# A change to a kernel

A Trainium2 kernel in Tile for eight cores. Each change is traced through the code before it is run; then its result is given, and at the end why.

## The inputs

From the reference program:

~~~python
kernel_name = 'mk_metaformer_d1_conv_nhwc256_r2_9c6d52'
~~~

The reference program's inputs, by name, type and shape, before any split over the cores:

~~~text
x: bfloat16 [1, 256, 64, 128]
L0_conv_protein_pair: bfloat16 [1, 256, 256, 64]
L0_conv_compound_pair: bfloat16 [1, 64, 64, 64]
L0_conv_z_mask: bfloat16 [1, 256, 64, 1]
L0_conv_ln_w: bfloat16 [128]
L0_conv_ln_b: bfloat16 [128]
L0_conv_lnc_w: bfloat16 [64]
L0_conv_lnc_b: bfloat16 [64]
L0_conv_gate_w: bfloat16 [128, 64]
L0_conv_gate_b: bfloat16 [64]
L0_conv_lin_w: bfloat16 [128, 64]
L0_conv_lin_b: bfloat16 [64]
L0_conv_eg_w: bfloat16 [128, 128]
L0_conv_eg_b: bfloat16 [128]
L0_conv_as_w: bfloat16 [64, 128]
L0_conv_as_b: bfloat16 [128]
L0_ffn_Wr: bfloat16 [128, 8]
L0_ffn_br: bfloat16 [8]
L0_ffn_ln_g: bfloat16 [8, 128]
L0_ffn_ln_b: bfloat16 [8, 128]
L0_ffn_W1: bfloat16 [8, 128, 512]
L0_ffn_b1: bfloat16 [8, 512]
L0_ffn_W2: bfloat16 [8, 512, 128]
L0_ffn_b2: bfloat16 [8, 128]
~~~

## The kernel

This version passes the check below.

~~~python
import concourse.bass as bass
import concourse.tile as tile
from concourse import mybir
from concourse.masks import make_identity
BF = mybir.dt.bfloat16
F32 = mybir.dt.float32
AF = mybir.ActivationFunctionType
OP = mybir.AluOpType
AX = mybir.AxisListType
CORES = ("core_a", "core_b", "hbm")
GROUPS = [list(range(8))]
I32 = mybir.dt.int32
C0 = 0.25
CAP = 64
def input_shard_spec():
    return {
        "x": (None, None, CORES, None),
        "L0_conv_z_mask": (None, None, CORES, None),
        "L0_conv_protein_pair": (None, None, None, CORES),
        "L0_conv_compound_pair": (None, None, None, CORES),
    }
def bc(ap, shape):
    return ap.to_broadcast(shape)
def kernel(tc, ins, outs):
    nc = tc.nc
    V, S, G, T, Y = nc.vector, nc.scalar, nc.gpsimd, nc.tensor, nc.sync
    out = outs[0]
    p = "L0_conv_"
    f = "L0_ffn_"
    ins = {k: v[tuple(slice(None) for _ in v.shape)] for k, v in ins.items()}
    x = ins["x"][0].rearrange("(h p) j d -> h p j d", p=128)
    with (
        tc.sbuf_pool(name="cst", bufs=1) as cst,
        tc.sbuf_pool(name="wk", bufs=2) as wk,
        tc.sbuf_pool(name="hb", bufs=3) as hb,
        tc.psum_pool(name="ps", bufs=2) as ps,
        tc.tile_pool(name="dr", bufs=1, space=bass.MemoryType.DRAM) as dr,
    ):
        xs = cst.tile([128, 2, 8, 128], BF, name="xs")
        pp = cst.tile([128, 2, 256, 8], BF, name="pp")
        w1r = cst.tile([128, 8, 512], BF, name="w1r")
        w2 = cst.tile([128, 8, 4, 128], BF, name="w2")
        vz = cst.tile([2, 128], BF, name="vz")
        wcat = cst.tile([128, 256], BF, name="wcat")
        bcat = cst.tile([1, 256], BF, name="bcat")
        msk = cst.tile([128, 2, 8], BF, name="msk")
        wr = cst.tile([128, 8], BF, name="wr")
        br = cst.tile([1, 8], BF, name="br")
        cp = cst.tile([64, 64, 8], BF, name="cp")
        vrow = cst.tile([18, 128], BF, name="vrow")
        asw = cst.tile([64, 128], BF, name="asw")
        asb = cst.tile([1, 128], BF, name="asb")
        b1 = cst.tile([1, 8, 512], BF, name="b1")
        b2d = cst.tile([128, 4, 128], BF, name="b2d")
        ident = cst.tile([128, 128], BF, name="ident")
        make_identity(nc, ident[:])
        G.dma_start(out=bcat[:, 0:64], in_=ins[p + "gate_b"].unsqueeze(0))
        G.dma_start(out=bcat[:, 64:192], in_=ins[p + "eg_b"].unsqueeze(0))
        G.dma_start(out=bcat[:, 192:256], in_=ins[p + "lin_b"].unsqueeze(0))
        G.dma_start(out=msk[:], in_=ins[p + "z_mask"][0].rearrange("(h p) j o -> p h (j o)", p=128))
        for h in range(2):
            Y.dma_start(out=xs[:, h], in_=x[h])
        S.dma_start(out=vz[0:1, :], in_=ins[p + "ln_w"].unsqueeze(0))
        S.dma_start(out=vz[1:2, :], in_=ins[p + "ln_b"].unsqueeze(0))
        S.dma_start(out=wcat[:, 0:64], in_=ins[p + "gate_w"])
        S.dma_start(out=wcat[:, 64:192], in_=ins[p + "eg_w"])
        S.dma_start(out=wcat[:, 192:256], in_=ins[p + "lin_w"])
        S.dma_start(out=wr[:], in_=ins[f + "Wr"])
        for h in range(2):
            Y.dma_start(out=pp[:, h], in_=ins[p + "protein_pair"][0, 128 * h:128 * h + 128])
        Y.dma_start(out=cp[:], in_=ins[p + "compound_pair"][0])
        Y.dma_start(out=w1r[:], in_=ins[f + "W1"].rearrange("e d h -> d e h"))
        Y.dma_start(out=w2[:].rearrange("k e c d -> k e (c d)"), in_=ins[f + "W2"].rearrange("e (k c) d -> k e (c d)", c=4))
        Y.dma_start(out=vrow[0:8, :], in_=ins[f + "ln_g"])
        Y.dma_start(out=vrow[8:16, :], in_=ins[f + "ln_b"])
        for k in range(2):
            Y.dma_start(out=vrow[16:17, 64 * k:64 * k + 64], in_=ins[p + "lnc_w"].unsqueeze(0))
            Y.dma_start(out=vrow[17:18, 64 * k:64 * k + 64], in_=ins[p + "lnc_b"].unsqueeze(0))
        Y.dma_start(out=asw[:], in_=ins[p + "as_w"])
        Y.dma_start(out=asb[:], in_=ins[p + "as_b"].unsqueeze(0))
        Y.dma_start(out=br[:], in_=ins[f + "br"].unsqueeze(0))
        Y.dma_start(out=b1[:].rearrange("p e h -> p (e h)"), in_=ins[f + "b1"].rearrange("e h -> (e h)").unsqueeze(0))
        S.preload_act_table(AF.Gelu)
        orow = cst.tile([1, 2, 128], BF, name="orow")
        V.memset(orow[:, 0], 1.0 / (128 * C0))
        V.memset(orow[:, 1], 1.0)
        c0 = cst.tile([128, 1], F32, name="c0")
        V.memset(c0[:], C0)
        ones = cst.tile([128, 128], BF, name="ones")
        G.memset(ones[:], 1.0)
        mh = cst.tile([128, 16], F32, name="mh")
        G.tensor_scalar(out=mh[:], in0=msk[:].rearrange("p h j -> p (h j)"), scalar1=0.5, scalar2=0.0, op0=OP.mult, op1=OP.add)
        mhx = cst.tile([128, 16, 64], BF, name="mhx")
        G.tensor_copy(out=mhx[:], in_=bc(mh[:].unsqueeze(2), [128, 16, 64]))
        G.memset(b2d[:], 0.0)
        for t in range(4):
            o = 64 * (t % 2) + 8 * t
            Y.dma_start(out=b2d[o:o + 8, t, :], in_=ins[f + "b2"])
        tag = cst.tile([128, 8, 8], I32, name="tag")
        G.iota(tag[:], pattern=[[0, 8], [-1, 8]], base=7, channel_multiplier=0)
        it = cst.tile([128, 64], F32, name="it")
        G.iota(it[:], pattern=[[1, 64]], base=-256, channel_multiplier=0, allow_small_or_imprecise_dtypes=True)
        islot = cst.tile([128, 64, 8], BF, name="islot")
        G.tensor_copy(out=islot[:], in_=bc(it[:].unsqueeze(2), [128, 64, 8]))
        pslot = cst.tile([128, 1], F32, name="pslot")
        for k in range(2):
            G.iota(pslot[64 * k:64 * k + 64, :], pattern=[[0, 1]], base=-256, channel_multiplier=1, allow_small_or_imprecise_dtypes=True)
        tri = cst.tile([128, 128], BF, name="tri")
        G.memset(tri[:], 1.0)
        G.affine_select(out=tri[:], in_=tri[:], pattern=[[1, 128]], compare_op=OP.is_gt, fill=0.0, base=0, channel_multiplier=-1)
        cpT = cst.tile([128, 4, 2, 64], BF, name="cpT")
        G.memset(cpT[:], 0.0)
        asd = cst.tile([128, 2, 128], BF, name="asd")
        G.memset(asd[:], 0.0)
        def tp_tile():
            return ps.tile([128, 1024], BF, tag="tp", name="tp")
        def tpf_tile():
            return ps.tile([128, 512], F32, tag="tp", name="tpf")
        def mm_tile():
            return ps.tile([128, 1024], F32, tag="mm", name="mm")
        def y_tile(dt=F32):
            return ps.tile([128, 512 if dt == F32 else 1024], dt, tag="y", name="y")
        def ln_chain(s, n, nt, specs, rs, nm):
            w = nt * len(specs)
            me, mo, qe, qo = s[:, :, 1], s[:, :, 4], s[:, :, 2], s[:, :, 5]
            d = wk.tile([128, nt], F32, tag=f"d{nt}", name="d")
            q = wk.tile([128, nt], F32, tag=f"q{nt}", name="q")
            v = wk.tile([128, w], F32, tag=f"v{w}", name="v")
            a = wk.tile([128, w], F32, tag=f"a{w}", name="a")
            L = []
            TT = lambda o, i0, i1, op: L.append(lambda: V.tensor_tensor(out=o, in0=i0, in1=i1, op=op))
            TS = lambda o, i0, s1, s2, op0, op1=OP.bypass: L.append(lambda: V.tensor_scalar(out=o, in0=i0, scalar1=s1, scalar2=s2, op0=op0, **({} if s2 is None else {"op1": op1})))
            ST = lambda o, i0, sc, i1, op0, op1: L.append(lambda: V.scalar_tensor_tensor(out=o, in0=i0, scalar=sc, in1=i1, op0=op0, op1=op1))
            TT(d[:], me, mo, OP.subtract)
            TT(q[:], qe, qo, OP.add)
            for k, (mul, eps) in enumerate(specs):
                sl = slice(nt * k, nt * k + nt)
                ST(v[:, sl], d[:], 0.25 * mul, d[:], OP.mult, OP.mult)
                TS(a[:, sl], q[:], mul / n, eps, OP.mult, OP.add)
            if nm is not None:
                TT(nm, me, mo, OP.add)
            TT(v[:], v[:], a[:], OP.add)
            if nm is not None:
                TS(nm, nm, -0.5, None, OP.mult)
            TS(rs.bitcast(I32), v[:].bitcast(I32), -0.5, float(0x5F3759DF), OP.mult, OP.add)
            TT(v[:], v[:], rs, OP.mult)
            ST(a[:], v[:], 0.5, rs, OP.mult, OP.mult)
            ST(rs, a[:], -1.5, rs, OP.add, OP.mult)
            ST(v[:], a[:], -1.5, v[:], OP.add, OP.mult)
            ST(a[:], v[:], 0.5, rs, OP.mult, OP.mult)
            ST(rs, a[:], -1.5, rs, OP.add, OP.mult)
            return L
        def run(*lists):
            lists = [list(l) for l in lists]
            while any(lists):
                for l in lists:
                    if l:
                        l.pop(0)()
        def fold_mat(eng, g, s, nm):
            mt = cst.tile([128, 128], BF, name=nm)
            eng.tensor_scalar(out=mt[:], in0=ident[:], scalar1=g, scalar2=s, op0=OP.mult, op1=OP.add)
            return mt
        st = cst.tile([128, 16, 6], F32, name="st")
        send1 = [cst.tile([128, 8, 8, 8], BF, name=f"send1_{h}") for h in range(2)]
        recv1 = [cst.tile([128, 8, 8, 8], BF, name=f"recv1_{h}") for h in range(2)]
        send2 = [cst.tile([128, 8, 8, 8], BF, name=f"send2_{h}") for h in range(2)]
        recv2 = [cst.tile([128, 8, 8, 8], BF, name=f"recv2_{h}") for h in range(2)]
        gm = cst.tile([128, 2, 8, 128], BF, name="gm")
        ppT = cst.tile([128, 8, 2, 256], BF, name="ppT")
        w1 = cst.tile([128, 8, 512], BF, name="w1")
        wz = cst.tile([128, 256], BF, name="wz")
        csb = cst.tile([128, 16], F32, name="csb")
        lgx = cst.tile([128, 2, 8, 8], F32, name="lgx")
        asbc = cst.tile([128, 128], BF, name="asbc")
        flat = lambda t: t[:].rearrange("p r a b -> p r (a b)")
        with (
            tc.collective(replica_groups=GROUPS, shared_outs=[t[:] for t in recv1 + recv2], sems=4) as cc,
            tc.manual_schedule(engines={mybir.EngineType.PE}),
        ):
            def send(k, dst, src):
                return cc.remote_dma_broadcast_einops(flat(dst), flat(src), remote_sem=cc.sems[k], rearrange="R p S f -> S p R f")
            vt = tp_tile()
            T.transpose(vt[:, 0:2], vz[:], ident[0:2, 0:2])
            vec = cst.tile([128, 2], F32, name="vecz")
            S.copy(out=vec[:], in_=vt[:, 0:2])
            sg = cst.tile([128, 2], F32, name="sgz")
            S.activation(out=sg[:, 0:1], in_=vec[:, 0:1], func=AF.Identity, scale=-1.0 / 128)
            S.activation(out=sg[:, 1:2], in_=vec[:, 1:2], func=AF.Identity, scale=1.0 / (128 * C0), bias=sg[:, 0:1])
            mz = cst.tile([128, 128], BF, name="mz")
            S.activation(out=mz[:], in_=ident[:], func=AF.Identity, scale=vec[:, 0:1], bias=sg[:, 1:2])
            rr, nms = [], []
            for h in range(2):
                for j in range(8):
                    V.bn_stats(out=st[:, h * 8 + j], in_=xs[:, h, j])
                nm = wk.tile([128, 8], F32, tag="nm8", name="nm")
                r = wk.tile([128, 8], F32, tag="r8", name="r")
                run(ln_chain(st[:, h * 8:h * 8 + 8], 128, 8, [(1.0 + 1e-5, 1e-11)], r[:], nm[:]))
                rr.append(r)
                nms.append(nm)
            xrs = []
            for h in range(2):
                xt = y_tile(BF)
                for j in range(8):
                    T.transpose(xt[:, 128 * j:128 * j + 128], xs[:, h, j], ident[:])
                xr = wk.tile([128, 1024], BF, tag="xr", name="xr")
                S.copy(out=xr[:], in_=xt[:])
                xrs.append(xr)
            m = mm_tile()
            T.matmul(m[:, 0:256], mz[:], wcat[:], start=True, stop=False)
            T.matmul(m[:, 0:256], orow[:, 0], bcat[:], start=False, stop=True)
            S.copy(out=wz[:], in_=m[:, 0:256])
            def pair_T(c):
                pt = y_tile(BF)
                ptv = pt[:].rearrange("p (c k i) -> p c k i", c=2, k=2)
                for k in range(2):
                    for kh in range(2):
                        for ih in range(2):
                            T.transpose(ptv[:, k, kh, 128 * ih:128 * ih + 128], pp[:, ih, 128 * kh:128 * kh + 128, c + k], ident[:])
                S.copy(out=ppT[:, c], in_=ptv[:, 0])
                V.tensor_copy(out=ppT[:, c + 1], in_=ptv[:, 1])
            pair_T(0)
            xTs = []
            def normalise(h):
                xh = wk.tile([128, 8, 128], BF, tag="xh", name="xh")
                for j in range(8):
                    (G if j in (2, 4, 7) else V).tensor_scalar(out=xh[:, j], in0=xs[:, h, j], scalar1=nms[h][:, j:j + 1], scalar2=rr[h][:, j:j + 1], op0=OP.add, op1=OP.mult)
                xt = tp_tile()
                xT = wk.tile([128, 1024], BF, tag="xT", name="xT")
                for j in range(8):
                    T.transpose(xt[:, 128 * j:128 * j + 128], xh[:, j], ident[:])
                S.activation(out=xT[:, 0:512], in_=xt[:, 0:512], func=AF.Identity, bias=c0[:], scale=1.0)
                V.tensor_scalar(out=xT[:, 512:1024], in0=xt[:, 512:1024], scalar1=C0, scalar2=None, op0=OP.add)
                xTs.append(xT)
            def gates_mm(h):
                ab = wk.tile([128, 8, 64], BF, tag="ab", name="ab")
                te = wk.tile([128, 8, 192], BF, tag="te", name="te")
                for q in range(2):
                    m = mm_tile()
                    mv = m[:].rearrange("p (t c) -> p t c", t=4)
                    for k in range(4):
                        j = 4 * q + k
                        T.matmul(mv[:, k], xTs[h][:, 128 * j:128 * j + 128], wz[:], start=True, stop=True)
                    js = slice(4 * q, 4 * q + 4)
                    S.activation(out=te[:, js], in_=mv[:, :, 0:192], func=AF.Tanh, scale=0.5)
                    V.scalar_tensor_tensor(out=ab[:, js], in0=te[:, js, 0:64], scalar=1.0, in1=mhx[:, 8 * h + 4 * q:8 * h + 4 * q + 4], op0=OP.add, op1=OP.mult)
                    V.tensor_tensor(out=send1[h][:, :, js, :].rearrange("p s j c -> p j s c"), in0=ab[:, js].rearrange("p j (s c) -> p j s c", s=8),
                                    in1=mv[:, :, 192:256].rearrange("p j (s c) -> p j s c", s=8), op=OP.mult)
                inc1.append(send(h, recv1[h], send1[h]))
                for j in range(8):
                    G.tensor_scalar(out=gm[:, h, j], in0=te[:, j, 64:192], scalar1=1.0, scalar2=mh[:, h * 8 + j:h * 8 + j + 1], op0=OP.add, op1=OP.mult)
            inc1 = []
            normalise(0)
            gates_mm(0)
            normalise(1)
            gates_mm(1)
            for h in range(2):
                cc.wait_inc(cc.sems[h], inc1[h], acquire=[recv1[h][:]])
            ct = y_tile(BF)
            for c in range(8):
                q, k = divmod(c, 2)
                T.transpose(ct[64 * k:64 * k + 64, 64 * q:64 * q + 64], cp[:, :, c], ident[0:64, 0:64])
            for k in range(2):
                V.tensor_copy(out=cpT[64 * k:64 * k + 64, :, k, :], in_=ct[64 * k:64 * k + 64, 0:256].rearrange("p (q j) -> p q j", q=4))
            for c in range(2, 8, 2):
                pair_T(c)
            vt = y_tile(BF)
            T.transpose(vt[:, 0:18], vrow[:], ident[0:18, 0:18])
            vec = cst.tile([128, 18], F32, name="vece")
            V.tensor_copy(out=vec[:], in_=vt[:, 0:18])
            sge = cst.tile([128, 8], F32, name="sge")
            se = cst.tile([128, 8], F32, name="se")
            V.tensor_scalar(out=sge[:], in0=vec[:, 0:8], scalar1=-1.0 / 128, scalar2=None, op0=OP.mult)
            V.scalar_tensor_tensor(out=se[:], in0=vec[:, 8:16], scalar=1.0 / (128 * C0), in1=sge[:], op0=OP.mult, op1=OP.add)
            mc = cst.tile([64, 128], BF, name="mc")
            lb = cst.tile([64, 128], BF, name="lb")
            for k in range(2):
                V.tensor_scalar(out=mc[:, 64 * k:64 * k + 64], in0=ident[0:64, 0:64], scalar1=-1.0 / 64, scalar2=vec[0:64, 16:17], op0=OP.add, op1=OP.mult)
            V.tensor_scalar(out=lb[:], in0=ones[0:64, :], scalar1=vec[0:64, 17:18], scalar2=None, op0=OP.mult)
            mes = [fold_mat(G, vec[:, e:e + 1], se[:, e:e + 1], f"me{e}") for e in range(8)]
            m = y_tile()
            for h in range(2):
                for j in range(8):
                    T.matmul(m[:, 64 * h + 8 * j:64 * h + 8 * j + 8], xrs[h][:, 128 * j:128 * j + 128], wr[:], start=True, stop=True)
            T.matmul(m[:, 128:136], ones[:], wr[:], start=True, stop=True)
            T.matmul(m[:, 136:144], orow[:, 1], br[:], start=True, stop=True)
            V.tensor_copy(out=lgx[:].rearrange("p h j e -> p (h j e)"), in_=m[:, 0:128])
            V.tensor_copy(out=csb[:], in_=m[:, 128:144])
            inc2 = []
            for ih in range(2):
                if ih == 1:
                    m = y_tile()
                    T.matmul(m[:, 0:128], mc[:], asw[:], start=True, stop=True)
                    T.matmul(m[:, 128:256], lb[:], asw[:], start=True, stop=False)
                    T.matmul(m[:, 128:256], orow[:, 1], asb[:], start=False, stop=True)
                    for k in range(2):
                        sl = slice(64 * k, 64 * k + 64)
                        S.copy(out=asd[sl, k], in_=m[sl, 0:128])
                    S.copy(out=asbc[:], in_=m[:, 128:256])
                at = tp_tile()
                for c in range(8):
                    q, k = divmod(c, 2)
                    T.transpose(at[64 * k:64 * k + 64, 128 * q:128 * q + 128],
                                recv1[ih][:, :, :, c].rearrange("p r j -> p (r j)"), ident[:])
                abT = wk.tile([128, 4, 128], BF, tag="abT", name="abT")
                S.copy(out=abT[:], in_=at[:, 0:512].rearrange("p (q i) -> p q i", q=4))
                bl = mm_tile()
                bv = bl[:, 0:512].rearrange("p (c j) -> p c j", c=8)
                for c in range(8):
                    for kh in range(2):
                        T.matmul(bv[:, c], ppT[:, c, kh, 128 * ih:128 * ih + 128],
                                 recv1[kh][:, :, :, c].rearrange("p r j -> p (r j)"), start=(c == 0 and kh == 0), stop=False, skip_group_check=True)
                for q in range(4):
                    last = T.matmul(bv[:, 2 * q:2 * q + 2], abT[:, q], cpT[:, q], start=False, stop=(q == 3), skip_group_check=True)
                src = bl[:, 0:512].rearrange("p (c r j) -> p r j c", c=8, r=8)
                V.tensor_copy(out=send2[ih][:, 0:4], in_=src[:, 0:4])
                S.copy(out=send2[ih][:, 4:8], in_=src[:, 4:8])
                inc2.append(send(2 + ih, recv2[ih], send2[ih]))
            for ih in range(2):
                cc.wait_inc(cc.sems[2 + ih], inc2[ih], acquire=[recv2[ih][:]])
        tt = cst.tile([128, 16, 128], F32, name="tt")
        xf = cst.tile([128, 16, 128], BF, name="xf")
        sel = cst.tile([128, 16, 8], BF, name="sel")
        pw = cst.tile([128, 4, 64], BF, name="pw")
        cmax = cst.tile([128, 4], BF, name="cmax")
        fin = cst.tile([128, 16, 128], BF, name="fin")
        st2 = cst.tile([128, 16, 6], F32, name="st2")
        st3 = cst.tile([128, 16, 6], F32, name="st3")
        rows = [dr.tile([64, 128], BF, name=f"rows{g}") for g in range(4)]
        xcs, pwts, mys = {}, {}, {}
        class unit:
            def __init__(self, t0, nt):
                self.t0, self.nt = t0, nt
                self.h, self.j0 = divmod(t0, 8)
                self.s2, self.s3 = st2[:, t0:t0 + nt], st3[:, t0:t0 + nt]
                w = lambda sh, tag, dt=F32: wk.tile([128] + sh, dt, tag=f"{tag}{nt}", name=tag)
                self.r, self.nm, self.r2, self.nr = w([nt], "r"), w([nt], "nm"), w([2 * nt], "r2"), w([nt], "nr")
                self.bl = w([nt, 64], "bl", BF)
                big = lambda t4, t8: wk.tile([128, nt, 128], BF, tag=t4 if nt == 4 else t8, name=t4)
                self.cu, self.cv, self.cT = big("cu4", "xh"), big("cv4", "xr"), big("cT4", "xT")
                self.lg, self.l2, self.mx, self.ms = w([nt, 8], "lg"), w([nt, 8], "l2"), w([nt, 8], "mx"), w([nt], "ms")
                self.ti = w([nt, 8], "ti", I32)
                self.m = {}
            def bn(self):
                return [lambda k=k: V.bn_stats(out=self.s2[:, k], in_=recv2[self.h][:, :, self.j0 + k, :]) for k in range(self.nt)]
            def c1(self):
                return ln_chain(self.s2, 64, self.nt, [(1.0, 1e-5)], self.r[:], None)
            def blc(self, k0, eng):
                (S.copy if eng is S else eng.tensor_copy)(out=self.bl[:, k0:k0 + 4].rearrange("p j (d c) -> p j d c", d=8),
                                                          in_=recv2[self.h][:, :, self.j0 + k0:self.j0 + k0 + 4, :].rearrange("p d j c -> p j d c"))
            def tr(self, k0):
                bt = tp_tile()
                for k in range(2):
                    T.transpose(bt[:, 128 * k:128 * k + 128], self.bl[:, k0 + 2 * k:k0 + 2 * k + 2].rearrange("p a b -> p (a b)"), ident[:])
                self.bT = wk.tile([128, 256], BF, tag="bT", name="bT")
                S.copy(out=self.bT[:], in_=bt[:, 0:256])
            def um(self, k0, ptile):
                m = self.m[k0] = ptile()
                for k in range(2):
                    T.matmul(m[:, 256 * k:256 * k + 256], self.bT[:, 128 * k:128 * k + 128], asd[:].rearrange("p a b -> p (a b)"), start=True, stop=True)
            def cus(self, k0):
                m = self.m[k0]
                return [lambda k=k: V.scalar_tensor_tensor(out=self.cu[:, k0 + k], in0=m[:, 128 * k:128 * k + 128], scalar=self.r[:, k0 + k:k0 + k + 1], in1=asbc[:], op0=OP.mult, op1=OP.add)
                        for k in range(4)]
            def cvs(self, k0, e0, e1):
                j = self.j0 + k0
                V.tensor_tensor(out=self.cv[:, k0:k0 + 4], in0=self.cu[:, k0:k0 + 4], in1=gm[:, self.h, j:j + 4], op=OP.mult)
                for k, eng in ((2, e1), (0, e0)):
                    eng.tensor_tensor(out=tt[:, self.t0 + k0 + k:self.t0 + k0 + k + 2], in0=self.cv[:, k0 + k:k0 + k + 2], in1=xs[:, self.h, j + k:j + k + 2], op=OP.add)
            def s3s(self, k0):
                return [lambda k=k: V.bn_stats(out=self.s3[:, k0 + k], in_=tt[:, self.t0 + k0 + k]) for k in range(4)]
            def c2(self):
                sh = [128, self.nt, 8]
                L = ln_chain(self.s3, 128, self.nt, [(1.0 + 1e-5, 1e-10), (1.0, 1e-5)], self.r2[:], self.nm[:])
                return L[:-2] + [lambda: V.tensor_tensor(out=self.l2[:], in0=bc(self.nm[:].unsqueeze(2), sh), in1=bc(csb[:, 0:8].unsqueeze(1), sh), op=OP.mult)] + L[-2:-1] + [
                    lambda: V.tensor_tensor(out=self.lg[:], in0=self.l2[:], in1=lgx[:, self.h, self.j0:self.j0 + self.nt], op=OP.add)] + L[-1:]
            def ct(self, k0, eng):
                ctp = tp_tile()
                for k in range(4):
                    T.transpose(ctp[:, 128 * k:128 * k + 128], self.cv[:, k0 + k], ident[:])
                (S.copy if eng is S else eng.tensor_copy)(out=self.cT[:, k0:k0 + 4], in_=ctp[:, 0:512].rearrange("p (k d) -> p k d", k=4))
            def mls(self, ptile):
                self.ml = ptile()
                for k in range(self.nt):
                    T.matmul(self.ml[:, 8 * k:8 * k + 8], self.cT[:, k], wr[:], start=True, stop=True)
            def nrs(self):
                V.tensor_tensor(out=self.nr[:], in0=self.nm[:], in1=self.r2[:, 0:self.nt], op=OP.mult)
            def xfs(self, engs):
                for k, eng in enumerate(engs):
                    o, i_ = xf[:, self.t0 + k], tt[:, self.t0 + k]
                    if eng is S:
                        S.activation(out=o, in_=i_, func=AF.Identity, scale=self.r2[:, k:k + 1], bias=self.nr[:, k:k + 1])
                    else:
                        eng.tensor_scalar(out=o, in0=i_, scalar1=self.nm[:, k:k + 1], scalar2=self.r2[:, k:k + 1], op0=OP.add, op1=OP.mult)
            def lgs(self):
                nt, lg, sh = self.nt, self.lg, [128, self.nt, 8]
                return [lambda: V.tensor_tensor(out=lg[:], in0=self.ml[:, 0:8 * nt].rearrange("p (j e) -> p j e", j=nt), in1=lg[:], op=OP.add),
                        lambda: V.tensor_tensor(out=lg[:], in0=lg[:], in1=bc(self.r2[:, nt:2 * nt].unsqueeze(2), sh), op=OP.mult),
                        lambda: V.tensor_tensor(out=lg[:], in0=lg[:], in1=bc(csb[:, 8:16].unsqueeze(1), sh), op=OP.add)]
            def top(self):
                nt, lg, ti, mx, sh = self.nt, self.lg, self.ti, self.mx, [128, self.nt, 8]
                lgi = lg[:].bitcast(I32)
                self.sl = sel[:, self.t0:self.t0 + nt]
                return [lambda: V.tensor_scalar(out=ti[:], in0=lgi, scalar1=31, scalar2=7, op0=OP.arith_shift_right, op1=OP.bitwise_and),
                        lambda: V.tensor_tensor(out=ti[:], in0=ti[:], in1=tag[:, 0:nt], op=OP.bitwise_xor),
                        lambda: V.scalar_tensor_tensor(out=lgi, in0=lgi, scalar=-8, in1=ti[:], op0=OP.bitwise_and, op1=OP.bitwise_or)] + [
                        lambda k=k: V.max(out=mx[:, k], in_=lg[:, k]) for k in range(nt)] + [
                        lambda: V.tensor_tensor(out=self.sl, in0=lg[:], in1=bc(mx[:, :, 1:2], sh), op=OP.is_ge)]
            def slots(self):
                nt, sl, g0, g1 = self.nt, self.sl, self.t0 // 4, (self.t0 + self.nt) // 4
                mp = tpf_tile()
                T.matmul(mp[:, 0:8 * nt], tri[:], sl.rearrange("p j e -> p (j e)"), start=True, stop=True)
                T.matmul(mp[:, 8 * nt:16 * nt], ones[:], sl.rearrange("p j e -> p (j e)"), start=True, stop=True)
                V.scalar_tensor_tensor(out=pw[:, g0:g1, 32:64], in0=sl.rearrange("p (g j) e -> p g (j e)", j=4), scalar=-256.0, in1=mp[:, 0:8 * nt].rearrange("p (g x) -> p g x", x=32), op0=OP.mult, op1=OP.add)
                return [lambda: V.tensor_reduce(out=cmax[:, g0:g0 + 1], in_=mp[:, 8 * nt:16 * nt], axis=AX.X, op=OP.max)]
            def weights(self):
                nt, sl, g0, g1, sh = self.nt, self.sl, self.t0 // 4, (self.t0 + self.nt) // 4, [128, self.nt, 8]
                return [lambda: V.tensor_tensor(out=self.ms[:], in0=self.mx[:, :, 0], in1=self.mx[:, :, 1], op=OP.add),
                        lambda: V.scalar_tensor_tensor(out=self.lg[:], in0=bc(self.ms[:].unsqueeze(2), sh), scalar=-0.5, in1=self.lg[:], op0=OP.mult, op1=OP.add)], [
                        lambda: S.activation(out=self.l2[:], in_=self.lg[:], func=AF.Tanh),
                        lambda: V.scalar_tensor_tensor(out=pw[:, g0:g1, 0:32], in0=self.l2[:].rearrange("p (g j) e -> p g (j e)", j=4), scalar=1.0, in1=sl.rearrange("p (g j) e -> p g (j e)", j=4), op0=OP.add, op1=OP.mult)]
        def onehots(g):
            xcs[g] = wk.tile([128, 8, 4, 64], BF, tag="xc", name="xc")
            pms = [wk.tile([128, 64, 8], BF, tag="pm", name="pm", bufs=4) for k in range(4)]
            return [lambda k=k: V.tensor_tensor(out=pms[k][:], in0=islot[:], in1=bc(pw[:, g, 32 + 8 * k:40 + 8 * k].unsqueeze(1), [128, 64, 8]), op=OP.is_equal) for k in range(4)], pms
        def gather(g, pms, k, m=None):
            m = tpf_tile()[:] if m is None else m
            T.matmul(m, xf[:, 4 * g + k], pms[k][:].rearrange("p s e -> p (s e)"), start=True, stop=True)
            o, i_ = xcs[g][:, :, k, :].rearrange("p e s -> p s e"), m.rearrange("p (s e) -> p s e", s=64)
            if k % 2 == 0:
                S.activation(out=o, in_=i_, func=AF.Identity, bias=c0[:], scale=1.0)
            else:
                V.tensor_scalar(out=o, in0=i_, scalar1=C0, scalar2=None, op0=OP.add)
        def back(g):
            wt = tp_tile()
            for k in range(2):
                T.transpose(wt[64 * k:64 * k + 64, 0:128], pw[:, g], ident[:])
            wgT = wk.tile([128, 128], BF, tag="wgT", name="wgT", bufs=3)
            V.tensor_copy(out=wgT[:], in_=wt[:, 0:128])
            Y.dma_start(out=rows[g][:], in_=wgT[0:64])
            pb = wk.tile([128, 4, 1024], BF, tag="pb", name="pb", bufs=1)
            rv_ = rows[g][:].rearrange("(w q r e) t -> r w q e t", w=2, q=2, r=2)
            for k in range(2):
                Y.dma_start(out=pb[64 * k:64 * k + 64], in_=bc(rv_[k].rearrange("w q e t -> (w q) (e t)").unsqueeze(0), [64, 4, 1024]))
            pwts[g] = wk.tile([128, 2, 8, 128], BF, tag="pwt", name="pwt"), wgT, pb
        def ways(g, engs):
            pwt, _, pb = pwts[g]
            pv = pwt[:].rearrange("p q e t -> p q (e t)")
            for k in range(2):
                V.tensor_scalar(out=pv[:, k], in0=pb[:, 2 + k], scalar1=pslot[:], scalar2=None, op0=OP.is_equal)
                engs[k].tensor_tensor(out=pv[:, k], in0=pv[:, k], in1=pb[:, k], op=OP.mult)
        steps = [(g, e) for g in range(4) for e in range(8)]
        hts, ysb = {}, {}
        def up(g, e):
            m = mm_tile()
            for c in range(4):
                T.matmul(m[:, 256 * c:256 * c + 256], w1[:, e, 128 * c:128 * c + 128], xcs[g][:, e].rearrange("p k s -> p (k s)"), start=True, stop=True)
            ht = hb.tile([128, 4, 256], BF, tag="ht", name="ht")
            hts[g, e] = ht
            S.activation(out=ht[:], in_=m[:].rearrange("p (c t) -> p c t", c=4), func=AF.Gelu)
        def down(g, e, y):
            ht = hts.pop((g, e))
            for q in range(2):
                o = y[:, 256 * (e % 2) + 128 * q:256 * (e % 2) + 128 * q + 128]
                for c in range(4):
                    T.matmul(o, ht[:, c, 128 * q:128 * q + 128], w2[:, e, c], start=(c == 0), stop=(c == 3))
        def combine(g, q0, nq, again):
            combine_mm(g, q0, nq, range(8), again)
            deliver(g, q0, nq, again)
        def combine_mm(g, q0, nq, es, again=False):
            pwt, wgT, _ = pwts[g]
            if es[0] == 0:
                mys[g, q0] = [tpf_tile() for r in range(2)]
            for e in es:
                for q in range(nq):
                    for r in range(2):
                        o = mys[g, q0][r][:, 128 * q:128 * q + 128]
                        sl = slice(64 * r, 64 * r + 64)
                        if e == 0 and not again:
                            T.matmul(o, wgT[sl], b2d[sl, 2 * (q0 + q) + r], start=(q == 0), stop=False, skip_group_check=True)
                        T.matmul(o, pwt[sl, q0 + q, e], ysb[g][sl, e, q0 + q], start=(again and e == 0 and q == 0), stop=(e == 7), skip_group_check=True)
        def deliver(g, q0, nq, again=False):
            nt = 2 * nq
            t0 = 4 * g + 2 * q0
            fv = fin[:, t0:t0 + nt]
            base = fv if again else tt[:, t0:t0 + nt]
            for r in range(2):
                V.scalar_tensor_tensor(out=fv.rearrange("p (q r) d -> p r q d", r=2)[:, r], in0=mys[g, 0][r][:, 128 * q0:128 * q0 + 128 * nq].rearrange("p (q d) -> p q d", q=nq), scalar=0.5,
                                       in1=base.rearrange("p (q r) d -> p r q d", r=2)[:, r], op0=OP.mult, op1=OP.add)
            every = wk.tile([128, 8, 128 * nt], BF, tag=f"every{nt}", name="every")
            with tc.collective(replica_groups=GROUPS, shared_outs=[every[:]], sems=1) as cc:
                (recv,) = cc.sems
                inc = cc.remote_dma_broadcast_einops(every[:], fv.rearrange("p j d -> p (j d)"), remote_sem=recv, repeat="R p f -> S p R f")
                cc.wait_inc(recv, inc, acquire=[every[:]])
            h, j0 = divmod(t0, 8)
            ov = out[0, 128 * h:128 * h + 128].rearrange("p (r j) d -> p r j d", r=8)
            Y.dma_start(out=ov[:, :, j0:j0 + nt, :], in_=every[:].rearrange("p r (j d) -> p r j d", j=nt))
        def fullest():
            call = wk.tile([128, 8, 2], BF, tag="call", name="call", bufs=1)
            cm = wk.tile([128, 2], BF, tag="cm", name="cm", bufs=1)
            V.tensor_reduce(out=cm[:], in_=bc(cmax[:, 0:3].unsqueeze(1), [128, 2, 3]), axis=AX.X, op=OP.max)
            with tc.collective(replica_groups=GROUPS, shared_outs=[call[:]], sems=1) as cc:
                (recv,) = cc.sems
                inc = cc.remote_dma_broadcast_einops(call[:], cm[:], remote_sem=recv, repeat="R p f -> S p R f")
                cc.wait_inc(recv, inc, acquire=[call[:]])
            return call
        def chip_max(call):
            big = wk.tile([128, 1], I32, tag="big", name="big", bufs=1)
            V.tensor_reduce(out=big[:], in_=call[:].rearrange("p r f -> p (r f)"), axis=AX.X, op=OP.max)
            return big
        def fold_w1(e):
            m = y_tile()
            T.matmul(m[:], mes[e][:], w1r[:, e], start=True, stop=False)
            T.matmul(m[:], orow[:, 0], b1[:, e], start=False, stop=True)
            S.copy(out=w1[:, e].rearrange("p (c k) -> p k c", c=4), in_=m[:].rearrange("p (k c) -> p k c", c=4))
        E = mybir.EngineType
        with tc.manual_schedule(engines={E.PE, E.DVE, E.Activation, E.Pool, E.SP}):
            u0, u1, u2 = unit(0, 4), unit(4, 4), unit(8, 8)
            with tc.issue_after(last.ins):
                for e in range(2):
                    fold_w1(e)
            u0.blc(0, G)
            u1.blc(0, G)
            run(u0.bn())
            run(u0.c1(), u1.bn())
            u0.tr(0)
            u0.um(0, mm_tile)
            run(u0.cus(0))
            u1.tr(0)
            u1.um(0, mm_tile)
            fold_w1(2)
            fold_w1(3)
            u0.cvs(0, V, G)
            u0.ct(0, S)
            u0.mls(tpf_tile)
            for e in range(4, 8):
                fold_w1(e)
            run(u0.s3s(0))
            run(u0.c2(), u1.c1())
            u0.nrs()
            u0.xfs([S] * 4)
            run(u0.lgs())
            run(u0.top(), u1.cus(0))
            cm = u0.slots()
            oh, pm = onehots(0)
            run(oh)
            gm0 = [mm_tile(), mm_tile()]
            u1.cvs(0, G, G)
            for k in range(4):
                gather(0, pm, k, gm0[k // 2][:, 512 * (k % 2):512 * (k % 2) + 512])
            u1.ct(0, V)
            wa0, wb0 = u0.weights()
            run(cm, wa0)
            st = {}
            def extra(n):
                if n == 0:
                    run(u1.s3s(0))
                    u2.blc(0, G)
                    u2.blc(4, G)
                    run(u1.c2(), u2.bn())
                    run(wb0)
                elif n == 1:
                    u1.mls(tpf_tile)
                    run(u1.lgs())
                    u1.xfs([G, V, G, V])
                    run(u1.top(), u2.c1())
                elif n == 2:
                    u2.tr(0)
                    st["wa"], st["wb"] = u1.weights()
                    run(st["wa"])
                elif n == 3:
                    cm = u1.slots()
                    oh, st[1] = onehots(1)
                    run(oh)
                    run(cm)
                    run(st["wb"])
                    back(0)
                elif n == 4:
                    for k in range(2):
                        gather(1, st[1], k)
                    u2.um(0, tpf_tile)
                elif n == 5:
                    for k in range(2, 4):
                        gather(1, st[1], k)
                    run(u2.cus(0))
                    u2.tr(4)
                elif n == 6:
                    u2.um(4, tpf_tile)
                    u2.cvs(0, G, G)
                    run(u2.cus(4))
                elif n == 7:
                    u2.cvs(4, G, V)
                    u2.ct(0, V)
                    run(u2.s3s(0))
                elif n == 8:
                    u2.ct(4, V)
                    run(u2.s3s(4))
                    run(u2.c2())
                elif n == 9:
                    u2.mls(tpf_tile)
                    u2.xfs([V, G] * 4)
                    run(u2.lgs())
                    run(u2.top())
                elif n == 10:
                    wa, st["wb"] = u2.weights()
                    run(wa)
                elif n == 11:
                    cm = u2.slots()
                    oh, st[2] = onehots(2)
                    run(oh)
                    run(cm)
                elif n == 12:
                    run(st["wb"])
                    for k in range(2):
                        gather(2, st[2], k)
                    ways(0, (V, V))
                    back(1)
                elif n == 13:
                    for k in range(2, 4):
                        gather(2, st[2], k)
                    st["call"] = fullest()
                elif n == 14:
                    combine(0, 0, 2, False)
                elif n == 15:
                    oh, st[3] = onehots(3)
                    run(oh)
                    ways(1, (V, V))
                    back(2)
                elif n == 17:
                    for k in range(2):
                        gather(3, st[3], k)
                elif n == 18:
                    for k in range(2, 4):
                        gather(3, st[3], k)
                    st["big"] = chip_max(st["call"])
                elif n == 20:
                    ways(2, (V, V))
                    back(3)
                elif n == 21:
                    combine(1, 0, 2, False)
                elif n == 24:
                    ways(3, (V, V))
                elif n == 26:
                    combine(2, 0, 2, False)
                elif n in (28, 30):
                    combine_mm(3, 0, 2, range(n - 28, n - 26))
            up(*steps[0])
            for n, (g, e) in enumerate(steps):
                if e == 0:
                    ysb[g] = wk.tile([128, 8, 2, 128], BF, tag="ysb", name="ysb")
                if n + 1 < len(steps):
                    up(*steps[n + 1])
                extra(n)
                if e % 2 == 0:
                    y = y_tile()
                down(g, e, y)
                if e % 2:
                    ev = ysb[g][:, e - 1:e + 1].rearrange("p e q d -> p (e q d)")
                    if n == 31:
                        S.copy(out=ev[:, 0:256], in_=y[:, 0:256])
                        V.tensor_copy(out=ev[:, 256:512], in_=y[:, 256:512])
                    elif g < 2:
                        S.copy(out=ev, in_=y[:])
                    else:
                        V.tensor_copy(out=ev, in_=y[:])
            combine_mm(3, 0, 2, range(4, 8))
            deliver(3, 0, 1)
            deliver(3, 1, 1)
            rv = nc.values_load(st["big"][0:1, 0:1], min_val=0, max_val=128)
        with tc.If(rv > CAP):
            V.tensor_scalar(out=islot[:], in0=islot[:], scalar1=64.0, scalar2=None, op0=OP.add)
            V.tensor_scalar(out=pslot[:], in0=pslot[:], scalar1=64.0, scalar2=None, op0=OP.add)
            for g in range(4):
                oh, pm = onehots(g)
                run(oh)
                for k in range(4):
                    gather(g, pm, k)
                back(g)
                ways(g, (V, V))
                ysb[g] = wk.tile([128, 8, 2, 128], BF, tag="ysb", name="ysb")
                for e in range(8):
                    if e % 2 == 0:
                        y = y_tile()
                    up(g, e)
                    down(g, e, y)
                    if e % 2:
                        S.copy(out=ysb[g][:, e - 1:e + 1].rearrange("p e q d -> p (e q d)"), in_=y[:])
                combine(g, 0, 2, True)
~~~

## The check

Each version is built for the chip and then run in the instruction-level simulator with its race detector on. The run must end, and the outputs must be finite and agree with the reference within bounds. A version can fail by a data race, a semaphore race, a deadlock, NaN or inf, wrong values, a read of memory that it has not written, or a refusal by the build. The simulator fills memory that was never written with NaN and refuses most reads of bytes that still belong to an earlier tile. Tile gives a tile its slot at its first write; tiles of one tag take their slots in the order in which the code first writes them, while other ready work may be reordered; a deadlock over slots is found when the kernel is built. The race detector takes semaphore waits and drains, with what follows from them, as order. Queue order serves between TensorE's matmuls and transposes, except in the row-tile case below; on another engine it does not order a compute instruction's write after an earlier compute instruction's read, whatever the distance. It also counts as data races, when nothing orders them, two engines on one PSUM bank and 32-partition quadrant, reads included; two matmuls from different row tiles of one tiling mode into one bank and quadrant; and two Pool instructions in which different Q7 cores both read or both write the same 16 partitions, the cores being counted from each operand's start partition. A wait on an engine's compute instruction covers its earlier compute instructions. Most reads of SBUF or PSUM bytes last written under another tensor's name are refused, padding included.

## Change 1, to the kernel above

~~~diff
--- before.py
+++ after.py
@@ -550,108 +550,63 @@
             u1.ct(0, V)
             wa0, wb0 = u0.weights()
             run(cm, wa0)
-            st = {}
-            def extra(n):
-                if n == 0:
-                    run(u1.s3s(0))
-                    u2.blc(0, G)
-                    u2.blc(4, G)
-                    run(u1.c2(), u2.bn())
-                    run(wb0)
-                elif n == 1:
-                    u1.mls(tpf_tile)
-                    run(u1.lgs())
-                    u1.xfs([G, V, G, V])
-                    run(u1.top(), u2.c1())
-                elif n == 2:
-                    u2.tr(0)
-                    st["wa"], st["wb"] = u1.weights()
-                    run(st["wa"])
-                elif n == 3:
-                    cm = u1.slots()
-                    oh, st[1] = onehots(1)
-                    run(oh)
-                    run(cm)
-                    run(st["wb"])
-                    back(0)
-                elif n == 4:
-                    for k in range(2):
-                        gather(1, st[1], k)
-                    u2.um(0, tpf_tile)
-                elif n == 5:
-                    for k in range(2, 4):
-                        gather(1, st[1], k)
-                    run(u2.cus(0))
-                    u2.tr(4)
-                elif n == 6:
-                    u2.um(4, tpf_tile)
-                    u2.cvs(0, G, G)
-                    run(u2.cus(4))
-                elif n == 7:
-                    u2.cvs(4, G, V)
-                    u2.ct(0, V)
-                    run(u2.s3s(0))
-                elif n == 8:
-                    u2.ct(4, V)
-                    run(u2.s3s(4))
-                    run(u2.c2())
-                elif n == 9:
-                    u2.mls(tpf_tile)
-                    u2.xfs([V, G] * 4)
-                    run(u2.lgs())
-                    run(u2.top())
-                elif n == 10:
-                    wa, st["wb"] = u2.weights()
-                    run(wa)
-                elif n == 11:
-                    cm = u2.slots()
-                    oh, st[2] = onehots(2)
-                    run(oh)
-                    run(cm)
-                elif n == 12:
-                    run(st["wb"])
-                    for k in range(2):
-                        gather(2, st[2], k)
-                    ways(0, (V, V))
-                    back(1)
-                elif n == 13:
-                    for k in range(2, 4):
-                        gather(2, st[2], k)
-                    st["call"] = fullest()
-                elif n == 14:
-                    combine(0, 0, 2, False)
-                elif n == 15:
-                    oh, st[3] = onehots(3)
-                    run(oh)
-                    ways(1, (V, V))
-                    back(2)
-                elif n == 17:
-                    for k in range(2):
-                        gather(3, st[3], k)
-                elif n == 18:
-                    for k in range(2, 4):
-                        gather(3, st[3], k)
-                    st["big"] = chip_max(st["call"])
-                elif n == 20:
-                    ways(2, (V, V))
-                    back(3)
-                elif n == 21:
-                    combine(1, 0, 2, False)
-                elif n == 24:
-                    ways(3, (V, V))
-                elif n == 26:
-                    combine(2, 0, 2, False)
-                elif n in (28, 30):
-                    combine_mm(3, 0, 2, range(n - 28, n - 26))
+        def chain_rest(u, xe, e2):
+            for k0 in range(0, u.nt, 4):
+                run(u.s3s(k0))
+            run(u.c2())
+            u.xfs(xe)
+        def route(u):
+            u.mls(tpf_tile)
+            run(u.lgs())
+            run(u.top())
+            cm = u.slots()
+            wa, wb = u.weights()
+            run(wa, cm)
+            run(wb)
+        def dispatch(g):
+            oh, pm = onehots(g)
+            for k in range(4):
+                oh[k]()
+                gather(g, pm, k)
+        chain_rest(u1, [G, V, G, V], None)
+        route(u1)
+        dispatch(1)
+        with tc.manual_schedule(engines={E.SP}):
+            run(wb0)
             up(*steps[0])
             for n, (g, e) in enumerate(steps):
                 if e == 0:
                     ysb[g] = wk.tile([128, 8, 2, 128], BF, tag="ysb", name="ysb")
+                if (g, e) == (0, 1):
+                    back(0)
+                    u2.blc(0, G)
+                    u2.blc(4, G)
+                    run(u2.bn())
+                    run(u2.c1())
+                    for k0 in (0, 4):
+                        u2.tr(k0)
+                        u2.um(k0, tpf_tile)
+                        run(u2.cus(k0))
+                        u2.cvs(k0, G, G)
+                        u2.ct(k0, V)
+                    chain_rest(u2, [V, G] * 4, None)
+                if (g, e) == (0, 5):
+                    route(u2)
+                if (g, e) in ((0, 6), (1, 6), (2, 2)):
+                    ways(g, (V, V))
+                    back(g + 1)
+                if (g, e) == (3, 0):
+                    ways(3, (V, V))
+                if (g, e) in ((1, 2), (2, 1)):
+                    dispatch(g + 1)
+                if (g, e) == (1, 4):
+                    call = fullest()
+                if (g, e) == (2, 4):
+                    big = chip_max(call)
+                if e % 2 == 0:
+                    y = y_tile()
                 if n + 1 < len(steps):
                     up(*steps[n + 1])
-                extra(n)
-                if e % 2 == 0:
-                    y = y_tile()
                 down(g, e, y)
                 if e % 2:
                     ev = ysb[g][:, e - 1:e + 1].rearrange("p e q d -> p (e q d)")
@@ -662,10 +617,13 @@
                         S.copy(out=ev, in_=y[:])
                     else:
                         V.tensor_copy(out=ev, in_=y[:])
-            combine_mm(3, 0, 2, range(4, 8))
+                if e == 1 and g > 0:
+                    combine(g - 1, 0, 2, False)
+                if g == 3 and e % 2:
+                    combine_mm(3, 0, 2, range(e - 1, e + 1))
             deliver(3, 0, 1)
             deliver(3, 1, 1)
-            rv = nc.values_load(st["big"][0:1, 0:1], min_val=0, max_val=128)
+            rv = nc.values_load(big[0:1, 0:1], min_val=0, max_val=128)
         with tc.If(rv > CAP):
             V.tensor_scalar(out=islot[:], in0=islot[:], scalar1=64.0, scalar2=None, op0=OP.add)
             V.tensor_scalar(out=pslot[:], in0=pslot[:], scalar1=64.0, scalar2=None, op0=OP.add)
~~~

### Trace

1. The hunks in order.
- Hunk 1, first part: `st` and `extra(n)` go. `chain_rest`, `route` and `dispatch` are defined at eight columns, which closes the five-engine `tc.manual_schedule` block after `run(cm, wa0)`. `chain_rest(u1)`, `route(u1)` and `dispatch(1)` then run outside any manual block.
- Hunk 1, second part: a new block `tc.manual_schedule(engines={E.SP})`, beside the old one and not inside it, holds the expert loop. It touches tags `tp`, `mm`, `y`, `xc`, `pm`, `wgT`, `pb`, `pwt`, `ysb`, `every4`, the collectives of `deliver` and `fullest`, and `y = y_tile()`, which moves above `up`.
- Hunk 2: `combine(g - 1, ...)` at `e == 1`, `combine_mm(3, ...)` after every odd `e` of g=3, and `big` in place of `st["big"]`.

2. Names. Is anything removed still read? `st["call"]` becomes `call`, set at (1,4) and read at (2,4). `big` is set at (2,4) and read by `values_load`. `wb0` comes from `wa0, wb0 = u0.weights()`. `E` is defined before the first block. The If body sets its own `oh`, `pm` and `y`. Closed.

3. Unit u1 after the split. The old block already ran `u1.c1()`, `u1.cus(0)`, `u1.cvs(0, G, G)` and `u1.ct(0, V)`. `chain_rest` runs `s3s(0)` on `tt[:, 4..7]`, which `cvs` wrote, then `c2` (r2, nm, l2, lg), then `xfs([G, V, G, V])`, which reads nm and r2. No entry is S, so `nr` is not needed. `route` goes `mls` (cT), `lgs`, `top`, `slots` (pw[:,1,32:64], cmax[:,1]), `weights` (pw[:,1,0:32]). Every read has an earlier writer under its own name.

4. Does `run(wa, cm)` followed by `run(wb)` break an order? `wa` rewrites `lg`, while `sel` was taken in `top` and `mx` before it. `wb` uses `l2` only after its last use in `c2`. Closed.

5. `dispatch(1)`: for k=0..3, `oh[k]()` then `gather`. Tag `pm` has bufs=4 and the slots come from `onehots(0)`, each freed by its `gather(0, k)` matmul, earlier in the code. Tag `tp` has two slots: k=0 is read by S, k=1 by V, and k=2 needs one of the two freed by its reader, which precedes it. `xcs[1]` takes the second `xc` slot. No cycle.

6. u2 at (0,1). `back(0)` needs pw[:,0] whole: columns 32:64 from `u0.slots()`, 0:32 from `run(wb0)` at the head of the block. Then `blc`, `bn`, `c1`; for k0=0 and 4: `tr` (a tp tile, bT), `um` (a tp tile), `cus`, `cvs`, `ct` (a tp tile). Each tp tile has its reader before the second one after it. `r`, written by `c1`, precedes `cus`. `cu`, `cv` and `cT` share tags xh, xr and xT with tiles of `normalise` and the first transposes, whose readers lie far earlier. `chain_rest(u2)` runs `s3s(0)`, `s3s(4)`, `c2` and eight `xfs`. `route(u2)` at (0,5) has `cT` complete and fills pw[:,2:4] and cmax[:,2]. The slice `cmax[:, 0:3]` in `fullest` at (1,4) is therefore written.

7. Tags across the loop, by trips.
- `xc`, two slots: `dispatch(2)` at (1,2) needs xcs[0] free; its last reader `up(0,7)` is issued at (0,6). `dispatch(3)` at (2,1) needs xcs[1] free; `up(1,7)` is issued at (1,6). `up(2,0)` at (1,7) and `up(3,0)` at (2,7) come after their dispatches.
- `pb`, one slot: back(0) at (0,1), ways(0) then back(1) at (0,6), ways(1) then back(2) at (1,6), ways(2) then back(3) at (2,2), ways(3) at (3,0). Strict alternation.
- `pwt`, two slots: ways(2) at (2,2) needs combine(0), at (1,1); ways(3) at (3,0) needs combine(1), at (2,1).
- `wgT`, three slots: back(3) at (2,2) needs combine(0). Good.
- `ysb`, two slots: the first write of ysb[2] at (2,1) needs combine(0); ysb[3] at (3,1) needs combine(1). In each trip the eviction comes before the new combine, and the freeing combine is a whole group earlier.

8. Does a combine lack input? combine(0) at (1,1): ysb[0] finished at (0,7), ways(0) at (0,6). combine(1) at (2,1): ways(1) at (1,6). combine(2) at (3,1): ways(2) at (2,2). For g=3, `range(e - 1, e + 1)` gives 0-1, 2-3, 4-5, 6-7; `es[0] == 0` only in the first, so `mys[3, 0]` is made once, and e=7 carries `stop`. It holds both `tp` slots from (3,1) to `deliver(3, 1, 1)`. Later tp users? Between (3,1) and that `deliver`, besides group 3's own `combine_mm` and `deliver` calls, only `up` (mm), `down` (y) and evictions remain. Closed.

9. PE is no longer in manual order. Can a start flag now land late? In `combine_mm` the only `start` is `start=(q == 0)` on the wgT matmul, the first write of each `mys` tile, and the slot is given at that write. The q=1 matmul has the same operands wgT and b2d, so it is not ready earlier. Within one set of columns the writes overlap and keep their order.

10. In `down`, a start at c=0 clears bits over the whole `y` bank, as the Trainium skill's PSUM page says. Could down(e+1) interleave with down(e)? That takes ht(e+1) ready while down(e) is partly issued and then preferred to older ready work. All eight matmuls of down(e) need one `ht` plus w2 and precede in the code, so they likely go first. This argument rests on that priority, so a small doubt stays.

11. Row tiles. `pwt[sl]` with sl=0:64 writes mys[0] and 64:128 writes mys[1]: two tiles, two banks. Interleaving cannot bring two row tiles into one bank, since reuse passes through the V read in `deliver`. The engine-to-engine bank conflicts are within tiles, where Tile places the waits. Closed.

12. Pool. The new order runs the same operands, all starting at partition 0 over 128 partitions, so each Q7 core stays on its own 16. Closed.

13. SP in code order: back(0), back(1), out of combine(0), back(2), out of combine(1), back(3), out of combine(2), the two last. Actually (2,1) precedes (2,2), which that list respects. Each waits only for work earlier in the code: the output at (1,1) needs ysb[0] and ways(0), both before it. By the same argument the earliest unfinished instruction always has its slot, since first writes of a tag keep code order. No deadlock follows.

14. Collectives. The sequence is deliver(0), fullest, deliver(1), deliver(2) and two for group 3, the same on all cores. Each has its own `shared_outs` and `sems=1` context and its `wait_inc` before the reader. `call` and `every4` (two slots) are released by `chip_max` and the output DMA. How `tc.collective` shares semaphores between contexts that free scheduling brings close together is not printed; no line shows a fault.

15. Weighing. No read lacks a writer, no tag cycles, and no operand or buffer is new. The riskiest new accesses are the PE accumulations outside manual order: `combine_mm` closes on `start=(q == 0)` being the tile's first write, and in `down` the older work likely goes first. The remaining doubt is collectives under automatic order and the order of the `down` matmuls. The forecast is a pass, with less parallel issue.

Verdict before the run: it passes the check (chance of passing: 77 in 100).

### Result

The version passed the check.

## Why change 1 passed

A near version read memory that it had not written, or went out of bounds:

~~~text
concourse.bass_interp.WorkerFailure: Worker process crashed during simulation: 1 (exit code 1), 2 (exit code 1), 3 (exit code 1), 5 (exit code 1), 6 (exit code 1), 8 (exit code 1)
Worker 1 raised RuntimeError: Attempt to read data for sbuf tensor pwt_1536 (id: 221) accessed memory that's potentially conflicting with
- pwt_1173 (line 444, id: 187)
(The other workers' errors are in this exception's `raised`, and on stderr.)
~~~

From that version to this one:

~~~diff
--- before.py
+++ after.py
@@ -596,5 +596,5 @@
                     ways(g, (V, V))
                     back(g + 1)
-                if (g, e) == (3, 2):
+                if (g, e) == (3, 0):
                     ways(3, (V, V))
                 if (g, e) in ((1, 2), (2, 1)):
~~~

The easiest place to break is group 3's combine, which now runs wholly inside the loop and starts earlier. `if g == 3 and e % 2:` makes its first call at the end of trip (3,1), and `T.matmul(o, pwt[sl, q0 + q, e], ...)` reads `pwt`. `back(3)`, at (2,2), only creates that tile. `ways(3, (V, V))` writes it, and `if (g, e) == (3, 0):` puts those writes one trip earlier.

In the near version `ways(3, ...)` stood at (3,2), after `combine_mm(3, 0, 2, range(0, 2))` in code order. The message names the pair: `pwt_1536` was read over bytes of `pwt_1173`. Tag `pwt` has two buffers, so these are likely the tiles of groups 3 and 1. Tile orders a read after the writes traced before it, so a write coded later cannot serve it. The deciding rule comes from the check and the message: most reads of bytes last written under another tile's name are refused, this matmul's among them.

The other groups keep a wide margin: `ways` at (0,6), (1,6) and (2,2), against combines at (1,1), (2,1) and (3,1). In the kernel before the change, `ways(3, ...)` came at n=24 and the first `combine_mm(3, ...)` at n=28.

On a chip. No chip run of this version is shown, and a pass in the simulator leaves that open.

The trace in hindsight. The forecast was right. Steps 7 and 8 carried it, but not fully: step 7 places "ways(3) at (3,0)" for slot reuse, and step 8 pairs a `ways` with the combines of groups 0, 1 and 2 only. For group 3 it checks `mys` and never sets (3,0) against the read at (3,1), the pair that failed nearby.

Step 9 is false in "the only `start` is `start=(q == 0)`": the pwt matmul has `start=(again and e == 0 and q == 0)`, true in the If arm. With `again` False its conclusion holds.

Step 12 is false in "runs the same operands": `u2.cvs(4, G, V)` became `u2.cvs(k0, G, G)`, so the add into `tt[:, 14:16]` moved from the Vector engine to Pool. It starts at partition 0 over 128 partitions like the others, so the conclusion stands.

Step 10 rested on a guess about the order of the `down` matmuls, and step 14 on unprinted collective code. The result settles both doubts for this build in the simulator only.

To carry over. When an accumulation is split and its first part moves earlier in a software-pipelined loop, check for each operand, the last group included, that its writing call stands before the first reading call in code order; a tile created earlier is not yet written.
